# A change to a kernel

A Trainium2 kernel in Tile. Each change is traced through the code before it is run; then its result is given, and at the end why.

## The reference

~~~python
import numpy as np
import jax
import jax.numpy as jnp
def _softmax(x, axis=-1):
    return jax.nn.softmax(x, axis=axis)
def _gelu(x):
    return jax.nn.gelu(x, approximate=True)
def _silu(x):
    return jax.nn.silu(x)
def _sigmoid(x):
    return jax.nn.sigmoid(x)
def _layernorm(x, axis=-1, eps=1e-05):
    m = jnp.mean(x, axis=axis, keepdims=True)
    v = jnp.var(x, axis=axis, keepdims=True)
    return (x - m) / jnp.sqrt(v + eps)
def _scatter_add(tgt, idx, src, axis=0):
    return tgt.at[idx].add(src)
def _segment_sum(src, seg, n):
    return jax.ops.segment_sum(src, seg, n)
kernel_name = 'mk_seq_postln_d1_jaxref_r4_eff9ad'
def setup_inputs(seed: int=0):
    np.random.seed(seed)
    _w = jnp.asarray
    def _L0_attn_setup():
        import jax, jax.numpy as jnp
        import numpy as np
        import math
        def _alibi_slopes(n_heads):
            def pow2(n):
                start = 2 ** (-2 ** (-(math.log2(n) - 3)))
                return [start ** i for i in range(n)]
            if math.log2(n_heads).is_integer():
                slopes = pow2(n_heads)
            else:
                closest = 2 ** math.floor(math.log2(n_heads))
                slopes = pow2(closest) + _alibi_slopes(2 * closest).tolist()[0::2][:n_heads - closest]
            return np.asarray(slopes, dtype=np.float32)
        key = jax.random.key(seed)
        ks = jax.random.split(key, 4)
        B, L, D = (2, 512, 256)
        s = 1.0 / math.sqrt(D)
        return {'x': jax.random.normal(ks[0], (B, L, D), jnp.float32), 'Wqkv': jax.random.normal(ks[1], (D, 3 * D), jnp.float32) * s, 'bqkv': jnp.zeros((3 * D,), jnp.float32), 'Wout': jax.random.normal(ks[2], (D, D), jnp.float32) * s, 'bout': jnp.zeros((D,), jnp.float32)}
    _L0_attn_in = _L0_attn_setup()
    def _L0_ffn_setup():
        import math
        import jax, jax.numpy as jnp
        import numpy as np
        NUM_EXPERTS = 8
        TOP_K = 2
        CAPACITY_FACTOR = 1.0
        B, S, H, I = (4, 512, 256, 1024)
        key = jax.random.key(seed)
        k_x, k_rw, k_wi, k_wo = jax.random.split(key, 4)
        x = jax.random.normal(k_x, (B, S, H), dtype=jnp.float32)
        lim = math.sqrt(6.0 / (H + NUM_EXPERTS))
        router_w = jax.random.uniform(k_rw, (NUM_EXPERTS, H), minval=-lim, maxval=lim, dtype=jnp.float32)
        router_b = jnp.zeros((NUM_EXPERTS,), dtype=jnp.float32)
        experts_inter = jax.random.normal(k_wi, (NUM_EXPERTS - 1, H, I), dtype=jnp.float32) / math.sqrt(H)
        experts_out = jax.random.normal(k_wo, (NUM_EXPERTS - 1, I, H), dtype=jnp.float32) / math.sqrt(I)
        return {'x': x, 'router_w': router_w, 'router_b': router_b, 'experts_inter': experts_inter, 'experts_out': experts_out}
    _L0_ffn_in = _L0_ffn_setup()
    _d = {'L0_attn_x': _L0_attn_in['x'], 'L0_attn_Wqkv': _L0_attn_in['Wqkv'], 'L0_attn_bqkv': _L0_attn_in['bqkv'], 'L0_attn_Wout': _L0_attn_in['Wout'], 'L0_attn_bout': _L0_attn_in['bout'], 'L0_ffn_router_w': _L0_ffn_in['router_w'], 'L0_ffn_router_b': _L0_ffn_in['router_b'], 'L0_ffn_experts_inter': _L0_ffn_in['experts_inter'], 'L0_ffn_experts_out': _L0_ffn_in['experts_out']}
    _x0 = _d['L0_attn_x']
    _d['L0_attn_x'] = jax.random.normal(jax.random.fold_in(jax.random.key(seed), 1), (2, 2048, 256), dtype=_x0.dtype)
    del _x0
    return _d
def reference(L0_attn_x, L0_attn_Wqkv, L0_attn_bqkv, L0_attn_Wout, L0_attn_bout, L0_ffn_router_w, L0_ffn_router_b, L0_ffn_experts_inter, L0_ffn_experts_out):
    def _L0_attn_ref(x, Wqkv, bqkv, Wout, bout):
        import jax, jax.numpy as jnp
        import numpy as np
        import math
        def _alibi_slopes(n_heads):
            def pow2(n):
                start = 2 ** (-2 ** (-(math.log2(n) - 3)))
                return [start ** i for i in range(n)]
            if math.log2(n_heads).is_integer():
                slopes = pow2(n_heads)
            else:
                closest = 2 ** math.floor(math.log2(n_heads))
                slopes = pow2(closest) + _alibi_slopes(2 * closest).tolist()[0::2][:n_heads - closest]
            return np.asarray(slopes, dtype=np.float32)
        n_heads = 16
        B, L, D = x.shape
        head_dim = D // n_heads
        qkv = (x @ Wqkv + bqkv).reshape(B, L, 3, n_heads, head_dim)
        q, k, v = (qkv[:, :, 0], qkv[:, :, 1], qkv[:, :, 2])
        scores = jnp.einsum('bqhd,bkhd->bhqk', q, k) / math.sqrt(head_dim)
        pos = jnp.arange(L)
        bias = -jnp.abs(pos[None, :] - pos[:, None]).astype(jnp.float32)
        slopes = jnp.asarray(_alibi_slopes(n_heads))
        scores = scores + slopes[None, :, None, None] * bias[None, None]
        probs = jax.nn.softmax(scores, axis=-1)
        out = jnp.einsum('bhqk,bkhd->bqhd', probs, v).reshape(B, L, D)
        return out @ Wout + bout
    def _L0_ffn_ref(x, router_w, router_b, experts_inter, experts_out):
        import math
        import jax, jax.numpy as jnp
        import numpy as np
        NUM_EXPERTS = 8
        TOP_K = 2
        CAPACITY_FACTOR = 1.0
        B, S, H, I = (4, 512, 256, 1024)
        batch, seq, hidden = x.shape
        n_exp = router_w.shape[0]
        n_tok = batch * seq
        cap = math.ceil(n_tok / n_exp * CAPACITY_FACTOR)
        logits = jnp.einsum('bsh,eh->bse', x, router_w) + router_b
        weights_flat = jax.nn.softmax(logits, axis=-1).reshape(n_tok, n_exp)
        x_flat = x.reshape(n_tok, hidden)
        topk_vals, topk_idx = jax.lax.top_k(weights_flat, TOP_K)
        rows = jnp.arange(n_tok)[:, None]
        topk_flat = jnp.zeros_like(weights_flat).at[rows, topk_idx].set(topk_vals)
        routing_mask = (topk_flat > 0).astype(jnp.int32)
        noop_w = topk_flat[:, -1]
        noop_mask = routing_mask[:, -1].astype(x.dtype)
        expert_w = topk_flat[:, :-1]
        expert_mask = routing_mask[:, :-1]
        sorted_indices = jnp.argsort(-expert_mask, axis=0)[:cap]
        sorted_mask = jnp.take_along_axis(expert_mask, sorted_indices, axis=0)
        used_idx = (sorted_indices * sorted_mask).reshape(-1)
        inputs = x_flat[used_idx] * sorted_mask.reshape(-1).astype(x.dtype)[:, None]
        inputs = inputs.reshape(cap, n_exp - 1, hidden)
        in_w = jnp.take_along_axis(expert_w, sorted_indices, axis=0)
        h = jax.nn.relu(jnp.einsum('ceh,ehi->cei', inputs, experts_inter))
        out = jnp.einsum('cei,eih->ceh', h, experts_out) * in_w[..., None]
        combined = jnp.zeros_like(x_flat).at[used_idx].add(out.reshape(-1, hidden))
        combined = combined + x_flat * (noop_w * noop_mask)[:, None]
        return combined.reshape(batch, seq, hidden)
    x = L0_attn_x
    x = _layernorm(x + _L0_attn_ref(x, L0_attn_Wqkv, L0_attn_bqkv, L0_attn_Wout, L0_attn_bout), axis=-1)
    x = _layernorm(x + _L0_ffn_ref(x, L0_ffn_router_w, L0_ffn_router_b, L0_ffn_experts_inter, L0_ffn_experts_out), axis=-1)
    return x
_drawn_inputs = setup_inputs
def setup_inputs(seed=0):
    import zlib
    import numpy as np
    out = dict(_drawn_inputs(seed))
    spreads = {'L0_attn_bqkv': (0.0, 0.1), 'L0_attn_bout': (0.0, 0.1), 'L0_ffn_router_b': (0.0, 0.1)}
    factors = {}
    for name, (base, spread) in spreads.items():
        noise = np.random.default_rng([zlib.crc32(name.encode()), seed]).standard_normal(out[name].shape)
        drawn = base * np.exp(spread * noise) if base else spread * noise
        out[name] = jnp.asarray(drawn.astype(out[name].dtype))
    for name, factor in factors.items():
        out[name] = (out[name] * factor).astype(out[name].dtype)
    return out
~~~

## The kernel

This version passes the check below. Parts that the changes do not touch are left out, as marked.

~~~python
import math
from contextlib import ExitStack
import numpy as np
import concourse.bass as bass
import concourse.tile as tile
from concourse import mybir
from concourse._compat import with_exitstack
from concourse.bass_types import dram_disjoint_views
from concourse.bass_types import dram_disjoint_views
F32 = mybir.dt.float32
F32R = mybir.dt.float32r
I32 = mybir.dt.int32
U32 = mybir.dt.uint32
AF = mybir.ActivationFunctionType
ALU = mybir.AluOpType
AX = mybir.AxisListType
P = 128
B, L, D = 2, 2048, 256
H, HD = 16, 16
G = 4
HG = H // G
NT = B * L // P
TB = L // P
QB = 512
NQB = L // QB
NE, CAP, FF = 7, 512, 1024
NX = NE + 1
NSLOT = NE * CAP
NTOK = B * L
ROW = D + NE + 1
EPS = 1e-5
SMALL_SCORE, SMALL_V, ZERO_EXP, SHIFT = 20.0, 1e6, 104.0, 40.0
# ... lines 33 to 36 left out
def shape_constants():
# ... lines 38 to 41 left out
    for n in range(NQB):
        lo, hi = n * QB, (n + 1) * QB
        inside, before, behind = (pos >= lo) & (pos < hi), pos < lo, pos >= hi
# ... lines 45 to 52 left out
    for g in range(G):
        for j in range(HG):
            kscale[32 * j + 16, g] = 1
            kscale[32 * j + 17 : 32 * j + 32, g] = 4 * slopes[g * HG + j]
    p = np.arange(P)
    dist = -np.abs(128 * np.arange(4)[None, :, None] + p[:, None, None] - np.arange(QB)[None, None, :])
    heads = np.zeros((P, 32), np.float32)
    for j in range(HG):
        heads[32 * j : 32 * j + HD, j] = 1
    s = slopes.astype(np.float64)
    col = np.arange(NE_COLS) - E_ZERO
    c_e = np.exp(SHIFT - s[:, None, None] * np.abs(col[None, None, :] - p[None, :, None]))
    tb, ta = np.arange(12, 0, -1), np.arange(12)
    fb = np.exp(SHIFT - s * (P * tb[None, :, None] - p[:, None, None]))
    fa = np.exp(SHIFT - s * (P * ta[None, :, None] + p[:, None, None]))
    row = np.repeat(s.reshape(G, HG), 32, axis=1)[:, :, None]
    ql = np.arange(QB)[None, None, :]
    c_fq = np.stack([np.exp(-row * ql), np.exp(-row * (QB - ql))], axis=2)
    small = np.concatenate(
        [
# ... lines 73 to 77 left out
            np.tile(NX - np.arange(NX), (P, 1)),
            np.tile(CAP * np.arange(NX), (P, 1)),
            np.tile(np.arange(NX) < NE, (P, 1)),
            (NSLOT + p)[:, None],
            np.tile(P * np.arange(8), (P, 1)),
            P * np.arange(NT)[None, :] + p[:, None],
        ],
        axis=1,
    ).astype(np.float32)
    return {
        "c_q": np.tile(q1, (HG, 1)),
# ... lines 89 to 102 stand in the diff
    const = ctx.enter_context(tc.tile_pool(name="const", bufs=1))
    small = ctx.enter_context(tc.tile_pool(name="small", bufs=2))
    ps_st = ctx.enter_context(tc.tile_pool(name="ps_st", bufs=3, space=bass.MemoryType.PSUM))
    ps_acc = ctx.enter_context(tc.tile_pool(name="ps_acc", bufs=2, space=bass.MemoryType.PSUM))
    dram = ctx.enter_context(tc.tile_pool(name="dram", bufs=1, space=bass.MemoryType.DRAM))
    xbuf = dram.tile([NSLOT + 8 * P, ROW], F32, name="xbuf")
    xbuf_by = dram_disjoint_views(xbuf[:, :], 8)
    abuf = dram.tile([NTOK, D], F32, name="abuf")
    abuf_by = dram_disjoint_views(abuf[:, :], CAP // P)
    qd = [[[dram.tile([8, 2, HD, QB], F32, name=f"qd_{b}_{m}_{i}") for i in range(NQB)] for m in range(2)] for b in range(B)]
    kd = [[[dram.tile([8, 2, HD, 2, QB], F32, name=f"kd_{b}_{m}_{i}") for i in range(NQB)] for m in range(2)] for b in range(B)]
    vd = [[dram.tile([P, 4, D], F32, name=f"vd_{b}_{i}") for i in range(NQB)] for b in range(B)]
    def st_tile(name):
        return ps_st.tile([P, 2, QB], F32, tag="st", name=name)
# ... lines 117 to 123 stand in the diff
    p_xr = ctx.enter_context(tc.tile_pool(name="p_xr", bufs=1))
    pctx = ExitStack()
    p_x = pctx.enter_context(tc.tile_pool(name="p_x", bufs=2, side="right"))
    p_s = pctx.enter_context(tc.tile_pool(name="p_s", bufs=2, side="right"))
    p_s1 = pctx.enter_context(tc.tile_pool(name="p_s1", bufs=1, side="right"))
    actx = ExitStack()
    p_k = actx.enter_context(tc.tile_pool(name="p_k", bufs=3))
    p_q = actx.enter_context(tc.tile_pool(name="p_q", bufs=2))
    p_v = actx.enter_context(tc.tile_pool(name="p_v", bufs=2))
    p_e = actx.enter_context(tc.tile_pool(name="p_e", bufs=1))
    p_pr = actx.enter_context(tc.tile_pool(name="p_pr", bufs=6))
    p_t = actx.enter_context(tc.tile_pool(name="p_t", bufs=1))
    p_pair = actx.enter_context(tc.tile_pool(name="p_pair", bufs=4))
    def load_x(b, i):
# ... lines 138 to 158 stand in the diff
        nc.sync.dma_start(out=fk_sb, in_=c_fk)
        nc.sync.dma_start(out=cs, in_=c_small)
        nc.sync.dma_start(out=rb_sb, in_=rb.partition_broadcast(P))
        nc.sync.dma_start(out=rw_sb, in_=rw.rearrange("(c p) e -> p c e", p=P))
    def load_residual(i):
        xs = x_all[:, 4 * i : 4 * i + 4, 0:D]
        nc.sync.dma_start(out=xs, in_=xv[:, 4 * i : 4 * i + 4, :])
        nc.gpsimd.tensor_tensor(xs, xs, bo_sb.unsqueeze(1).to_broadcast([P, 4, D]), ALU.add)
# ... lines 167 to 179 stand in the diff
        at += n
        return cs[:, at - n : at]
    ident, ones, before = part(P), part(P), part(P)
    part(32 + G)
    rank, first_slot, computes = part(NX), part(NX), part(NX)
    spare, spare_of = part(1), part(8)
    token = part(NT)
    keep_w = const.tile([P, NT], F32, name="keep_w")
    base = const.tile([P, 5, NX], F32, name="base")
    bad = const.tile([1, 2], F32, name="bad")
    n2 = const.tile([P, B, 2, 2, NQB], F32, name="n2")
    vm = const.tile([P, B, NQB, 2], F32, name="vm")
    def rstd(var, n, name):
        nv = small.tile([P, n], F32, tag=f"nv{n}", name=f"nv_{name}")
        s0 = small.tile([P, n], F32, tag=f"s0{n}", name=f"s0_{name}")
        r0 = small.tile([P, n], F32, tag=f"r0{n}", name=f"r0_{name}")
# ... lines 196 to 200 left out
        for _ in range(3):
# ... lines 202 to 208 left out
    def project_qk(b, m, i, xb, queue=nc.sync):
        n0 = f"{b}_{m}_{i}"
        hi = p_s.tile([P, 2, QB], F32R, tag="hi", name=f"hi_{n0}")
        lo = p_s.tile([P, 2, QB], F32R, tag="lo", name=f"lo_{n0}")
        for a, dst in ((1, kd), (0, qd)):
            ps = st_tile(f"qk_{n0}_{a}")
            for c in range(2):
                nc.tensor.matmul(
# ... lines 217 to 223 stand in the diff
                    queue.dma_start(out=to, in_=half[:, a, :].bitcast(F32))
            yield 2
        sq = p_s1.tile([P, 2, QB], F32, tag="sq", name=f"sq_{n0}")
        hf = hi.bitcast(F32)
        nc.gpsimd.tensor_tensor(sq, hf, hf, ALU.mult)
        yield 6
        ps = st_tile(f"nrm_{n0}")
        for a in range(2):
            for c in range(4):
                nc.tensor.matmul(
                    ps[32 * c : 32 * c + 32, 0, a * P : (a + 1) * P],
                    blk,
                    sq[:, a, c * P : (c + 1) * P],
                    start=True,
                    stop=True,
                )
        nc.vector.tensor_reduce(
            n2[:, b, m, :, i], ps[:, 0, 0 : 2 * P].rearrange("p (a t) -> p a t", a=2), AX.X, ALU.max
        )
    def project_v(b, i, xb, keep=None, queue=nc.sync):
        vs = p_s.tile([P, 4, D], F32, tag="vs", name=f"vs_{b}_{i}")
        for h in range(2):
            ps = st_tile(f"v_{b}_{i}_{h}")
            for u in range(2):
                for c in range(2):
                    t = 2 * h + u
                    nc.tensor.matmul(
                        ps[:, 0, u * D : (u + 1) * D],
                        xb[:, c, t * P : (t + 1) * P],
                        wv_sb[:, c, :],
                        start=(c == 0),
# ... lines 255 to 269 stand in the diff
            keep(vs)
    def project_all(b):
        xb = load_x(b, 0)
        for i in range(NQB):
            xb_next = load_x(b, i + 1) if i + 1 < NQB else None
            yield 1
            for m in range(2):
                yield from project_qk(b, m, i, xb)
                yield 2
            yield from project_v(b, i, xb)
            yield 2
            xb = xb_next
    def find_flag():
        mx = small.tile([P, 2, B, 2], F32, tag="mx", name="mx")
        top = small.tile([P, 1], F32, tag="mxt", name="mxt")
        for a in range(2):
            nc.vector.tensor_reduce(mx[:, a, :, :], n2[:, :, :, a, :], AX.X, ALU.max)
        nc.vector.tensor_reduce(top, vm.rearrange("p b i h -> p (b i h)"), AX.X, ALU.max)
        yield 4
        ps = st_tile("flag_s")
        for a in range(2):
            nc.tensor.transpose(ps[0:4, a, 0:P], mx[:, a, :, :].rearrange("p b m -> p (b m)"), ident)
        nc.tensor.transpose(ps[0:1, 0, P : 2 * P], top, ident)
        by_head = small.tile([4, 2, 32], F32, tag="mxh", name="mxh")
        nc.vector.tensor_reduce(by_head, ps[0:4, :, 0:P].rearrange("p a (c h) -> p a h c", c=4), AX.X, ALU.max)
        nc.vector.tensor_tensor(by_head[:, 0, :], by_head[:, 0, :], by_head[:, 1, :], ALU.mult)
        high = small.tile([4, 1], F32, tag="mx4", name="mx4")
        nc.vector.tensor_reduce(high, by_head[:, 0, :], AX.X, ALU.max)
# ... lines 298 to 304 stand in the diff
        nc.vector.tensor_reduce(two[:, 1:2], ps[0:1, 0, 0:4], AX.X, ALU.max)
        one = small.tile([1, 1], F32, tag="one", name="one")
        nc.vector.tensor_reduce(one, two, AX.X, ALU.max)
        nc.vector.tensor_scalar(bad[:, 0:1], one, 1.0, None, ALU.is_gt)
    def reach(g, hp):
        return int((2 * SMALL_SCORE + ZERO_EXP) / slopes[4 * g + 2 * hp + 1]) + 1
    def pieces(g, hp, n):
        r = reach(g, hp)
# ... lines 313 to 315 left out
        if g == 0:
            tiles = [4 * n + 1] + [t for t in range(TB) if t != 4 * n + 1]
            for t in tiles:
# ... lines 319 to 322 left out
                if q0 < q1:
                    found.append(("E", t, q0, q1))
            return found
        for d in range(1, 4 * n + 1):
            q1 = min(QB, up(r - P * (d - 1)))
            if q1 > 0:
                found.append(("B", 4 * n - d, 0, q1))
        partial = [f for f in found if f[3] < QB]
        found = [f for f in found if f[3] == QB]
        after = []
        for d in range(TB - 4 * n - 4):
            q0 = max(0, down(QB + P * d - r))
            if q0 < QB:
                after.append(("A", 4 * n + 4 + d, q0, QB))
# ... lines 337 to 339 left out
    def bins(found):
        made, fill = [[]], 0
        for kind, t, q0, q1 in found:
            if fill and (fill == QB or q1 - q0 == QB and kind != "E"):
                made.append([])
                fill = 0
            while q0 < q1:
                if fill == QB:
                    made.append([])
                    fill = 0
                w = min(q1 - q0, QB - fill)
                made[-1].append((kind, t, q0, q0 + w, fill))
                fill += w
# ... lines 353 to 355 left out
    ready = []
    waiting = []
    def later(gen, wait=0):
        waiting.append([step + wait, gen])
    def pump():
        for w in waiting:
            if w[0] <= step:
                try:
                    wait = next(w[1])
                except StopIteration:
                    waiting.remove(w)
                    return
                if wait is not None:
                    w[0] = step + wait
                    return
    def finish(gen):
        for w in [w for w in waiting if w[1] is gen]:
            waiting.remove(w)
        for _ in gen:
            pass
    def project_out(b, m, n, at_t):
        ps = st_tile(f"o_{b}_{m}_{n}").rearrange("p a (u e) -> p (a u) e", e=D)
        for u in range(4):
            nc.tensor.matmul(ps[:, u, :], at_t[:, u * P : (u + 1) * P], wo_sb[:, m, :], start=True, stop=True)
        xs = x_all[:, b * TB + 4 * n : b * TB + 4 * n + 4, 0:D]
        nc.vector.tensor_tensor(xs, ps, xs, ALU.add)
        if m == 1:
            yield from route(b, n)
        yield 0
    def unit_tiles(b, g):
        ks = [p_k.tile([P, L], F32R, tag="k", name=f"k_{b}_{g}_{hp}") for hp in range(2)]
        return ks, p_v.tile([P, TB, HG * HD], F32, tag="vu", name=f"vu_{b}_{g}")
# ... lines 388 to 394 stand in the diff
    def load_values(b, g, i, vu):
        nc.sync.dma_start(
            out=vu[:, 4 * i : 4 * i + 4, :], in_=vd[b][i][:, :, g * HG * HD : (g + 1) * HG * HD]
        )
    def load_unit(b, g):
        ks, vu = unit_tiles(b, g)
        for i in range(NQB):
            load_keys(b, g, i, ks)
        for i in range(NQB):
            load_values(b, g, i, vu)
# ... lines 405 to 422 stand in the diff
        v4 = vu.rearrange("p t (j d) -> p t j d", j=HG)
        if g == 0:
            nc.gpsimd.tensor_copy(va[:, :, :, 0:HD], v4)
            nc.gpsimd.memset(va[:, :, :, HD:32], 1.0)
            return va
        parts = []
        if n:
            parts.append((0, 4 * n, fk_sb[:, 0, 12 - 4 * n : 12, HG * g : HG * g + HG]))
        if n < NQB - 1:
            parts.append((4 * n + 4, TB, fk_sb[:, 1, 0 : 12 - 4 * n, HG * g : HG * g + HG]))
        for t0, t1, f in parts:
            fb = f.unsqueeze(3).to_broadcast([P, t1 - t0, HG, HD])
            nc.gpsimd.tensor_tensor(va[:, t0:t1, :, 0:HD], v4[:, t0:t1], fb, ALU.mult)
            nc.gpsimd.tensor_copy(va[:, t0:t1, :, HD:32], fb)
        d = slice(4 * n, 4 * n + 4)
        nc.gpsimd.tensor_copy(va[:, d, :, 0:HD], v4[:, d])
        nc.gpsimd.memset(va[:, d, :, HD:32], 1.0)
# ... lines 440 to 442 left out
    def add_values(s):
        blk_, made = s
        n_most = max(len(b_) for _, b_, _ in made)
        for idx in range(n_most):
            for hp, bin_, pr in made:
# ... lines 448 to 450 left out
                for jj in range(2):
                    j = 2 * hp + jj
                    key = (kind, j)
                    blk_["left"][key] -= q1 - q0
                    nc.tensor.matmul(
                        blk_["acc"](kind)[32 * j : 32 * j + 32, q0:q1],
                        blk_["va"][:, t, j, :],
                        pr[:, jj, c0 : c0 + q1 - q0],
# ... lines 459 to 465 left out
    def block(b, g, n, ks, va, e_t, f_t, q_t):
# ... lines 467 to 470 left out
        for hp in range(2):
# ... lines 472 to 512 left out
        for i in range(max(len(p_) for p_ in packed)):
            made = []
            for hp in range(2):
# ... lines 516 to 530 left out
                pr = p_pr.tile([P, 2, QB], F32, tag="pr", name=f"pr_{n0}_{i}_{hp}")
# ... lines 532 to 544 left out
    def route(b, n):
        last = (b, n) == (B - 1, NQB - 1)
# ... lines 547 to 561 left out
        ps = st_tile(f"rt_{n0}")
# ... lines 563 to 567 left out
        xr = p_xr.tile([P, 4, ROW], F32, tag="xr", name=f"xr_{n0}").rearrange("p u d -> p (u d)")[:, 0 : 2 * QB].rearrange("p (c l) -> p c l", c=2)
# ... lines 569 to 593 left out
        top, tot = thin("top"), thin("tot")
# ... lines 595 to 624 left out
        kept = p_xr.tile([P, 4, ROW], F32, tag="xr", name=f"kept_{n0}")[:, :, 0:D]
# ... lines 626 to 632 left out
        ps = st_tile(f"cnt_{n0}")
# ... lines 634 to 650 left out
        slot_i = p_rt.tile([P, 2, 4], U32, tag="slot", name=f"slot_{n0}")
        for k in range(2):
            nc.vector.tensor_tensor(tmp, hot[k], pos, ALU.mult)
            nc.vector.tensor_reduce(top, tmp, AX.X, ALU.add)
            nc.vector.scalar_tensor_tensor(
                tot, top, 0.0, spare_of[:, 4 * k : 4 * k + 4], ALU.is_ge, ALU.mult
            )
            nc.vector.scalar_tensor_tensor(slot_i[:, k, :], top, spare, tot, ALU.add, ALU.add)
        for u in range(4):
            for k in range(2):
                nc.gpsimd.indirect_dma_start(
                    out=xbuf_by[4 * k + u],
                    out_offset=bass.IndirectOffsetOnAxis(ap=slot_i[:, k, u : u + 1], axis=0),
# ... lines 664 to 666 left out
        if (b, n) == (B - 1, NQB - 2):
            one = small.tile([1, 1], F32, tag="one", name="fill")
            nc.vector.tensor_reduce(one, base[0:1, 0, 0:NE], AX.X, ALU.min)
            nc.vector.tensor_scalar(bad[:, 1:2], one, float(CAP), None, ALU.is_lt)
            nc.vector.tensor_reduce(one, bad, AX.X, ALU.max)
            nc.vector.tensor_scalar(flag, one, 0.0, None, ALU.is_gt)
        routed.append((b, n))
    NC = FF // P
    def load_expert(e):
        w1_sb = p_w.tile([P, 2, FF], F32, tag="w1", name=f"w1_{e}")
        w2_sb = p_w.tile([P, NC, D], F32, tag="w2", name=f"w2_{e}")
        nc.sync.dma_start(out=w1_sb, in_=w1[e].rearrange("(c p) f -> p c f", p=P))
        nc.sync.dma_start(out=w2_sb, in_=w2[e].rearrange("(c p) d -> p c d", p=P))
        return w1_sb, w2_sb
    mctx = ExitStack()
    mctx.enter_context(tc.manual_schedule(engines={mybir.EngineType.PE, mybir.EngineType.Activation}))
    units = [(b, g, range(NQB)) for b in range(B) for g in range(G)]
    units[-3:] = [(1, g, n) for n in (range(NQB - 1), range(NQB - 1, NQB)) for g in (1, 2, 3)]
# ... lines 685 to 737 stand in the diff
        fs = None if f_t is None else (f_t[:, 0, :], f_t[:, 1, :])
# ... lines 739 to 752 stand in the diff
                if (nb, ng) == (0, 2):
                    finish(other_half)
                if (nb, ng) == (1, 0):
                    finish(second)
# ... lines 757 to 762 stand in the diff
        if (b, g) == (0, 1):
            later(second)
        if (b, g) == (0, G - 1):
            later(find_flag())
        if (b, g) == (1, 0):
            pctx.close()
            p_w = ctx.enter_context(tc.tile_pool(name="p_w", bufs=2, side="right"))
            expert_w = {0: load_expert(0)}
            p_x0 = ctx.enter_context(tc.tile_pool(name="p_x0", bufs=1, side="right"))
    while pending:
        add_values(pending.pop(0))
    while len(routed) < B * NQB - 1:
        step += 1
        pump()
    while len(waiting) > 1:
        step += 1
        pump()
    actx.close()
    p_f = ctx.enter_context(tc.tile_pool(name="p_f", bufs=2))
    p_y = ctx.enter_context(tc.tile_pool(name="p_y", bufs=4))
# ... lines 783 to 786 left out
    out_by = [out_rows] + dram_disjoint_views(out_rows, CAP // P - 1)
    def expert_x(e):
        xe = (p_f if e else p_x0).tile([P, CAP // P, ROW], F32, tag="xe", name=f"xe_{e}")
        nc.sync.dma_start(out=xe, in_=xbuf[e * CAP : (e + 1) * CAP, :].rearrange("(s p) d -> p s d", p=P))
        return xe
    def transpose_xe(e, xe):
        ps = st_tile(f"xep_{e}")
        for c in range(2):
            for s in range(CAP // P):
                nc.tensor.transpose(ps[:, c, s * P : (s + 1) * P], xe[:, s, c * P : (c + 1) * P], ident)
        xet = p_f.tile([P, 2, CAP], F32, tag="xet", name=f"xet_{e}")
# ... lines 798 to 833 left out
    rows, scales = {}, {}
# ... lines 835 to 936 left out
    while waiting:
# ... lines 938 to 941 left out
def general_path(ctx, tc, x, wq, wk, wv, wo, bq, bk, bv, bout, rw, rb, w1, w2, c_q, c_k, c_dist, c_small, out):
    nc = tc.nc
    slopes = alibi_slopes()
    const = ctx.enter_context(tc.tile_pool(name="g_const", bufs=1))
    small = ctx.enter_context(tc.tile_pool(name="g_small", bufs=2))
    ps_st = ctx.enter_context(tc.tile_pool(name="g_ps_st", bufs=3, space=bass.MemoryType.PSUM))
    ps_acc = ctx.enter_context(tc.tile_pool(name="g_ps_acc", bufs=2, space=bass.MemoryType.PSUM))
    dram = ctx.enter_context(tc.tile_pool(name="g_dram", bufs=1, space=bass.MemoryType.DRAM))
    xbuf = dram.tile([NSLOT + P, D], F32, name="gp_xbuf")
    ybuf = dram.tile([NSLOT + P, D], F32, name="gp_ybuf")
    def st_tile(name):
        return ps_st.tile([P, 2, QB], F32, tag="st", name=name)
# ... lines 954 to 960 left out
    wv_sb = const.tile([P, 2, D], F32, name="gp_wv_sb")
    wo_sb = const.tile([P, G, D], F32, name="gp_wo_sb")
# ... lines 963 to 975 left out
    bv_sb = const.tile([P, D], F32, name="gp_bv_sb")
    bo_sb = const.tile([P, D], F32, name="gp_bo_sb")
# ... lines 978 to 991 left out
    ident, ones, before = part(P), part(P), part(P)
# ... lines 993 to 1016 left out
    p_rt = ctx.enter_context(tc.tile_pool(name="g_p_rt", bufs=1))
    actx = ExitStack()
    p_xt = actx.enter_context(tc.tile_pool(name="g_p_xt", bufs=1))
    p_qk = actx.enter_context(tc.tile_pool(name="g_p_qk", bufs=2))
    p_pr = actx.enter_context(tc.tile_pool(name="g_p_pr", bufs=3))
    p_one = actx.enter_context(tc.tile_pool(name="g_p_one", bufs=1))
    xts = {}
    def transpose_x(b):
        xt = p_xt.tile([P, 2, L], F32, tag="xt", name=f"gp_xt_{b}")
# ... lines 1026 to 1036 left out
    def project(b, g):
        if g == 0:
            transpose_x(b)
        xt = xts[b]
# ... lines 1041 to 1055 left out
        ps = st_tile(f"gp_v_{n0}")
# ... lines 1057 to 1076 left out
    def shift(b, g, qt, kt):
        n0 = f"{b}_{g}"
        for t in range(TB):
# ... lines 1080 to 1103 left out
            top = small.tile([P, HG], F32, tag="top", name=f"gp_top_{n0}_{t}")
# ... lines 1105 to 1112 left out
    def attend(b, g, qt, kt, va, at_t, n):
        n0 = f"{b}_{g}_{n}"
        acc = ps_acc.tile([P, QB], F32, tag="acc", name=f"gp_acc_{n0}")
        for t in range(TB):
            for hp in range(2):
# ... lines 1118 to 1137 left out
                pr = p_pr.tile([P, 2, QB], F32, tag="pr", name=f"gp_pr_{n0}_{t}_{hp}")
# ... lines 1139 to 1156 left out
    def route(b):
# ... lines 1158 to 1165 left out
        for i in range(TB // 4):
# ... lines 1167 to 1173 left out
            xr = p_rt.tile([P, 2, QB], F32, tag="xr", name=f"gp_xr_{b}_{i}")
# ... lines 1175 to 1200 left out
        top, tot = thin("top"), thin("tot")
# ... lines 1202 to 1224 left out
        ps = st_tile(f"gp_cnt_{b}")
# ... lines 1226 to 1286 left out
    for e in range(NE):
        w1_sb = p_w.tile([P, 2, FF], F32, tag="w1", name=f"gp_w1_{e}")
        w2_sb = p_w.tile([P, NC, D], F32, tag="w2", name=f"gp_w2_{e}")
# ... lines 1290 to 1293 left out
        ps = st_tile(f"gp_xep_{e}")
# ... lines 1295 to 1315 left out
        ps = st_tile(f"gp_y_{e}").rearrange("p a (u d) -> p (a u) d", d=D)
# ... lines 1317 to 1321 left out
        ye = p_f.tile([P, CAP // P, D], F32, tag="ye", name=f"gp_ye_{e}")
        nc.scalar.copy(ye, ps)
        nc.sync.dma_start(out=ybuf[e * CAP : (e + 1) * CAP, :].rearrange("(s p) d -> p s d", p=P), in_=ye)
    of = out.rearrange("b (t p) d -> p (b t) d", p=P)
    p_y = ctx.enter_context(tc.tile_pool(name="g_p_y", bufs=8))
    for i in range(NT // 4):
        mv = small.tile([P, 4, 2], F32, tag="mv2", name=f"gp_mv2_{i}")
        for u in range(4):
# ... lines 1330 to 1332 left out
            for k in range(2):
                y = p_y.tile([P, D], F32, tag="y", name=f"gp_y_{t}_{k}")
                nc.gpsimd.indirect_dma_start(
# ... lines 1336 to 1338 left out
                    in_offset=bass.IndirectOffsetOnAxis(ap=slot_i[:, t, k : k + 1], axis=0),
                )
                ys.append(y)
# ... lines 1342 to 1344 left out
            st6 = small.tile([P, 6], F32, tag="st6", name=f"gp_st6o_{t}")
            nc.vector.bn_stats(st6, xs)
            nc.vector.bn_aggr(mv[:, u, :], st6)
        rs = rstd(mv[:, :, 1], 4, f"ln2_{i}")
        for u in range(4):
            xs = x_all[:, 4 * i + u, :]
            nc.vector.tensor_scalar(xs, xs, mv[:, u, 0:1], rs[:, u : u + 1], ALU.subtract, ALU.mult)
        nc.sync.dma_start(out=of[:, 4 * i : 4 * i + 4, :], in_=x_all[:, 4 * i : 4 * i + 4, :])
# ... lines 1353 to 1358 stand in the diff
    a = {k: np.asarray(v) for k, v in inputs.items()}
    wqkv, bqkv = a["L0_attn_Wqkv"], a["L0_attn_bqkv"]
    wo = np.ascontiguousarray(heads_apart(a["L0_attn_Wout"].T).T)
    arrays = {
        "x": a["L0_attn_x"],
# ... lines 1364 to 1371 stand in the diff
        "wo": wo.reshape(G, P, D).transpose(1, 0, 2).reshape(P, G * D),
        "wod": a["L0_attn_Wout"].reshape(2, 2, HG, HD, D).transpose(2, 1, 3, 0, 4).reshape(P, 2 * D),
        "bq": heads_apart(bqkv[:D]).reshape(G, P).T,
        "bk": heads_apart(bqkv[D : 2 * D]).reshape(G, P).T,
        "bv": bqkv[2 * D :],
        "bout": a["L0_attn_bout"],
        "rw": a["L0_ffn_router_w"].T,
        "rb": a["L0_ffn_router_b"],
        "w1": a["L0_ffn_experts_inter"],
        "w2": a["L0_ffn_experts_out"],
        **shape_constants(),
    }
    arrays = {k: np.ascontiguousarray(v) for k, v in arrays.items()}
# ... lines 1385 to 1394 stand in the diff
        tc.strict_bb_all_engine_barrier()
        need = nc.values_load(flag[0:1, 0:1], min_val=0, max_val=1)
        with tc.If(need > 0):
            general_path(tc, **general, out=out)
    r = run_bass_kernel_spmd(nc, [{f"in_{k}": v for k, v in arrays.items()}], core_ids=[0])
    return r.results[0]["out_0"]
~~~

## The check

Each version is built for the chip and then run in the instruction-level simulator with its race detector on. The run must end, and the outputs must be finite and agree with the reference within bounds. A version can fail by a data race, a semaphore race, a deadlock, NaN or inf, wrong values, a read of memory that it has not written, or a refusal by the build. The simulator fills memory that was never written with NaN and refuses most reads of bytes that still belong to an earlier tile. Tile gives a tile its slot at its first write; tiles of one tag take their slots in the order in which the code first writes them, while other ready work may be reordered; a deadlock over slots is found when the kernel is built.

## Change 1, to the kernel above

~~~diff
--- before.py
+++ after.py
@@ -89,14 +89,13 @@
         "c_k": np.tile(k1, (HG, 1)),
         "c_dist": dist.astype(np.float32).reshape(P, 4 * QB),
         "c_small": small,
-        "c_blk": (p[:, None] // HD == np.arange(32)[None, :]).astype(np.float32),
         "c_e": c_e.astype(np.float32),
         "c_fk": np.stack([fb, fa], axis=1).astype(np.float32),
         "c_fq": c_fq.astype(np.float32),
     }
 @with_exitstack
 def fast_path(
-    ctx, tc, x, xt, wq, wk, wv, wo, bq, bk, bv, bout, rw, rb, w1, w2, c_small, c_blk, c_e, c_fk, c_fq, flag, out
+    ctx, tc, x, xt, w0, first, wq, wk, wv, wo, bout, rw, rb, w1, w2, c_small, c_e, c_fk, c_fq, flag, out
 ):
     nc = tc.nc
     slopes = alibi_slopes()
@@ -117,7 +116,7 @@
     wqk_sb = const.tile([P, 2, 2, D], F32, name="wqk_sb")
     wv_sb = const.tile([P, 2, D], F32, name="wv_sb")
     wo_sb = const.tile([P, 2, D], F32, name="wo_sb")
-    bqk_sb = const.tile([P, 2, 2], F32, name="bqk_sb")
+    first_sb = const.tile([P, first.shape[1]], F32, name="first_sb")
     cs = const.tile([P, c_small.shape[1]], F32, name="cs")
     x_all = const.tile([P, NT, ROW], F32, name="x_all")
     p_rt = ctx.enter_context(tc.tile_pool(name="p_rt", bufs=2))
@@ -138,21 +137,26 @@
         xb = p_x.tile([P, 2, QB], F32, tag="xb", name=f"xb_{b}_{i}")
         nc.sync.dma_start(out=xb, in_=xt[b].rearrange("(c p) l -> p c l", p=P)[:, :, i * QB : (i + 1) * QB])
         return xb
-    xbs = [load_x(0, 0), load_x(0, 1)]
-    for a, w, bias in ((1, wk, bk), (0, wq, bq)):
-        nc.scalar.dma_start(out=wqk_sb[:, a, :, :], in_=w.rearrange("(c p) m -> p c m", p=P))
-        nc.scalar.dma_start(out=bqk_sb[:, a, :], in_=bias)
-    nc.scalar.dma_start(out=wv_sb, in_=wv.rearrange("(c p) m -> p c m", p=P))
-    bv_sb = const.tile([P, D], F32, name="bv_sb")
-    nc.scalar.dma_start(out=bv_sb, in_=bv.partition_broadcast(P))
-    blk = const.tile([P, 32], F32, name="blk")
-    nc.scalar.dma_start(out=blk, in_=c_blk)
+    w0_sb = p_xr.tile([P, 4 * ROW], F32, tag="xr", name="w0_sb")[:, 0 : 8 * P].rearrange(
+        "p (c h a m) -> p c h a m", c=2, h=2, a=2
+    )
+    nc.scalar.dma_start(out=first_sb, in_=first)
+    nc.scalar.dma_start(out=w0_sb, in_=w0.rearrange("(c p) (h a m) -> p c h a m", p=P, h=2, a=2))
+    xbs = [load_x(0, 0)]
+    nc.sync.dma_start(out=wqk_sb[:, 1, :, :], in_=wk.rearrange("(c p) m -> p c m", p=P))
+    xbs.append(load_x(0, 1))
+    nc.sync.dma_start(out=wqk_sb[:, 0, :, :], in_=wq.rearrange("(c p) m -> p c m", p=P))
+    nc.sync.dma_start(out=wv_sb, in_=wv.rearrange("(c p) m -> p c m", p=P))
+    bqk_sb = first_sb[:, 6:10].rearrange("p (a m) -> p a m", a=2)
+    bv_sb = first_sb[:, 10:12]
+    blk = first_sb[:, 12:44]
     fk_sb = const.tile([P, 2, 12, H], F32, name="fk_sb")
     bo_sb = const.tile([P, D], F32, name="bo_sb")
     rb_sb = const.tile([P, NX], F32, name="rb_sb")
     rw_sb = const.tile([P, 2, NX], F32, name="rw_sb")
-    fill = p_xr.tile([P, 4, ROW], F32, tag="xr", name="fill")
+    fill = []
     xv = x.rearrange("b (t p) d -> p (b t) d", p=P)
+    last = {}
     def load_rest():
         nc.sync.dma_start(out=bo_sb, in_=bout.partition_broadcast(P))
         nc.sync.dma_start(out=wo_sb, in_=wo.rearrange("p (m e) -> p m e", m=2))
@@ -167,13 +171,22 @@
         nc.gpsimd.tensor_copy(x_all[:, 4 * i : 4 * i + 4, D + NE].bitcast(U32), token[:, 4 * i : 4 * i + 4])
     def clear_slots():
         for e in range(NE):
-            nc.sync.dma_start(out=xbuf[e * CAP : (e + 1) * CAP, :].rearrange("(s p) d -> p s d", p=P), in_=fill)
+            nc.sync.dma_start(out=xbuf[e * CAP : (e + 1) * CAP, :].rearrange("(s p) d -> p s d", p=P), in_=fill[0])
         nc.sync.dma_start(
-            out=abuf[NTOK - QB : NTOK, :].rearrange("(s p) d -> p s d", p=P), in_=fill[:, :, 0:D]
+            out=abuf[NTOK - QB : NTOK, :].rearrange("(s p) d -> p s d", p=P), in_=fill[0][:, :, 0:D]
         )
+    def whole_bias():
+        yield 0
+        rows = p_pr.tile([P, 2, QB], F32, tag="pr", name="bv_rows")[:, :, 0:P]
+        nc.vector.tensor_copy(rows, bv_sb.unsqueeze(2).to_broadcast([P, 2, P]))
+        ps = st_tile("bo")
+        for m in range(2):
+            nc.tensor.matmul(ps[:, 0, 0:D], rows[:, m, :], wo_sb[:, m, :], start=(m == 0), stop=(m == 1))
+        nc.vector.tensor_tensor(bo_sb, ps[:, 0, 0:D], bo_sb, ALU.add)
     def make_fill():
-        nc.gpsimd.memset(fill, 0.0)
-        nc.gpsimd.tensor_copy(fill[:, :, D + NE].bitcast(U32), token[:, NT - 4 : NT])
+        fill.append(p_xr.tile([P, 4, ROW], F32, tag="xr", name="fill"))
+        nc.gpsimd.memset(fill[0], 0.0)
+        nc.gpsimd.tensor_copy(fill[0][:, :, D + NE].bitcast(U32), token[:, NT - 4 : NT])
     at = 0
     def part(n):
         nonlocal at
@@ -217,7 +230,10 @@
                     ps[:, 0, :], wqk_sb[:, a, c, m * P : (m + 1) * P], xb[:, c, :], start=(c == 0), stop=(c == 1)
                 )
             bias = bqk_sb[:, a, m : m + 1]
-            nc.vector.tensor_scalar(hi[:, a, :], ps[:, 0, :], bias, None, ALU.add)
+            if (b, m) == (0, 0):
+                nc.scalar.activation(hi[:, a, :], ps[:, 0, :], AF.Identity, bias=bias)
+            else:
+                nc.vector.tensor_scalar(hi[:, a, :], ps[:, 0, :], bias, None, ALU.add)
             nc.vector.scalar_tensor_tensor(lo[:, a, :], ps[:, 0, :], bias, hi[:, a, :].bitcast(F32), ALU.add, ALU.subtract)
             for r, half in enumerate((hi, lo)):
                 for to in (dst[b][m][i][:, c, :, r, :] for c in range(2)) if a else (dst[b][m][i][:, r, :, :],):
@@ -255,15 +271,14 @@
                         stop=(c == 1),
                     )
             vh = vs[:, 2 * h : 2 * h + 2, :]
-            nc.vector.tensor_tensor(
-                vh,
-                ps[:, 0, :].rearrange("p (u d) -> p u d", d=D),
-                bv_sb.unsqueeze(1).to_broadcast([P, 2, D]),
-                ALU.add,
-            )
-            nc.vector.tensor_reduce(
-                vm[:, b, i, h : h + 1], vh.rearrange("p u d -> p (u d)"), AX.X, ALU.max, apply_absolute_value=True
-            )
+            vf, top = vh.rearrange("p u d -> p (u d)"), vm[:, b, i, h : h + 1]
+            if b == 0:
+                nc.scalar.copy(vf, ps[:, 0, :])
+                nc.scalar.activation(ps[:, 0, :], ps[:, 0, :], AF.Square, accum_out=top)
+            else:
+                nc.vector.tensor_copy(vf, ps[:, 0, :])
+                nc.vector.tensor_reduce(top, vf, AX.X, ALU.max, apply_absolute_value=True)
+                nc.gpsimd.tensor_tensor(top, top, top, ALU.mult)
             yield 2
         queue.dma_start(out=vd[b][i], in_=vs)
         if keep is not None:
@@ -298,7 +313,7 @@
         nc.vector.tensor_scalar(high, high, 0.99 / (4 * SMALL_SCORE) ** 2 / 0.98, None, ALU.mult)
         two = small.tile([1, 2], F32, tag="two", name="two")
         nc.vector.tensor_reduce(two[:, 0:1], ps[0:1, 0, P : 2 * P], AX.X, ALU.max)
-        nc.vector.tensor_scalar(two[:, 0:1], two[:, 0:1], 1.0 / SMALL_V, None, ALU.mult)
+        nc.vector.tensor_scalar(two[:, 0:1], two[:, 0:1], 1.0 / SMALL_V**2, None, ALU.mult)
         yield 4
         ps = st_tile("flag_t")
         nc.tensor.transpose(ps[0:1, 0, 0:4], high, ident[0:4, 0:4])
@@ -388,7 +403,7 @@
     def load_keys(b, g, i, ks, queue=nc.sync):
         for hp in range(2):
             h0 = 4 * (g % 2) + 2 * hp
-            queue.dma_start(
+            last["k"] = queue.dma_start(
                 out=ks[hp][:, i * QB : (i + 1) * QB].bitcast(F32),
                 in_=kd[b][g // 2][i][h0 : h0 + 2].rearrange("h i d r c -> (h i d r) c"),
             )
@@ -405,18 +420,23 @@
         return ks, vu
     def load_tables(b, g, queue=nc.sync):
         e = p_e.tile([P, HG, NE_COLS], F32, tag="e", name=f"e_{b}_{g}")
-        queue.dma_start(out=e, in_=c_e[HG * g : HG * g + HG].rearrange("h p x -> p h x"))
+        for j in range(0, HG, 2 if queue is nc.scalar else HG):
+            hs = slice(j, j + (2 if queue is nc.scalar else HG))
+            queue.dma_start(out=e[:, hs, :], in_=c_e[HG * g : HG * g + HG][hs].rearrange("h p x -> p h x"))
         f = None
         if g:
             f = p_e.tile([P, 2, QB], F32, tag="f", name=f"f_{b}_{g}")
-            nc.sync.dma_start(out=f, in_=c_fq[g])
+            with tc.issue_after(last["q"].ins):
+                nc.sync.dma_start(out=f, in_=c_fq[g])
         return e, f
     def load_q(b, g, n, queue=nc.sync):
         q = p_q.tile([P, 2, QB], F32R, tag="q", name=f"q_{b}_{g}_{n}")
         for hp in range(2):
             h0 = 4 * (g % 2) + 2 * hp
             rows = qd[b][g // 2][n][h0 : h0 + 2].rearrange("h r d c -> (h r d) c")
-            queue.dma_start(out=q[:, hp, :].bitcast(F32), in_=rows.unsqueeze(1).to_broadcast([64, 2, QB]))
+            last["q"] = queue.dma_start(
+                out=q[:, hp, :].bitcast(F32), in_=rows.unsqueeze(1).to_broadcast([64, 2, QB])
+            )
         return q
     def values(b, g, n, vu):
         va = p_v.tile([P, TB, HG, 32], F32, tag="va", name=f"va_{b}_{g}_{n}")
@@ -685,53 +705,98 @@
     ks, vu = unit_tiles(0, 0)
     va_first = p_v.tile([P, TB, HG, 32], F32, tag="va", name="va_0_0_0")
     nc.gpsimd.memset(va_first[:, :, :, HD:32], 1.0)
-    def first_block(i):
-        queue = nc.sync if i else nc.scalar
-        gen = project_qk(0, 0, i, xbs[i], queue)
-        next(gen)
-        if i == 0:
-            first_tables.append(load_tables(0, 0, queue))
-        next(gen)
-        load_keys(0, 0, i, ks, queue)
-        if i == 0:
-            q_first.append(load_q(0, 0, 0, queue))
+    def early(hp):
+        ps = st_tile(f"qk0_{hp}")
+        for a in range(2):
+            for c in range(2):
+                nc.tensor.matmul(ps[:, a, :], w0_sb[:, c, hp, a, :], xbs[0][:, c, :], start=(c == 0), stop=(c == 1))
+        for a in range(2):
+            both = p_pr.tile([P, 2, QB], F32, tag="pr", name=f"both_{hp}_{a}")
+            nc.scalar.activation(
+                both[:, 0, :], ps[:, a, :], AF.Identity, bias=first_sb[:, 2 * hp + a : 2 * hp + a + 1]
+            )
+            nc.vector.tensor_copy(both[:, 1, :].bitcast(F32R), both[:, 0, :])
+            nc.vector.scalar_tensor_tensor(
+                q_first[:, hp, :] if a else ks[hp][:, 0:QB],
+                both[:, 1, :],
+                first_sb[:, 4 + a : 5 + a],
+                both[:, 0, :],
+                ALU.mult,
+                ALU.add,
+            )
+    def first_values(i):
         def keep(vs):
             nc.gpsimd.tensor_copy(
                 va_first[:, 4 * i : 4 * i + 4, :, 0:HD],
                 vs[:, :, 0 : HG * HD].rearrange("p t (j d) -> p t j d", j=HG),
             )
-        for _ in project_v(0, i, xbs[i], keep, queue):
+        for _ in project_v(0, i, xbs[i], keep):
             pass
-        xbs.append(load_x(0, (i + 2) % NQB))
-        ready.append(i)
-        return gen
-    def other_blocks(gen):
-        for i in range(2, NQB):
+    def next_x():
+        if len(xbs) < 2 * NQB:
+            xbs.append(load_x(0, len(xbs) % NQB))
+    def first_blocks():
+        one = project_qk(0, 0, 1, xbs[1])
+        next(one)
+        load_keys(0, 0, 1, ks)
+        yield 0
+        first_values(0)
+        yield 0
+        next(one)
+        yield 0
+        first_values(1)
+        ready.append(1)
+        yield 0
+        nought = project_qk(0, 0, 0, xbs[0])
+        for _ in range(2):
+            next(nought)
             yield 0
-            nxt_gen = first_block(i)
-            yield 0
+        next_x()
+        next_x()
+        for gen in (one, nought):
             for _ in gen:
                 yield 0
-            gen = nxt_gen
+        gen = iter(())
+        for i in range(2, NQB):
+            two = project_qk(0, 0, i, xbs[i])
+            next(two)
+            yield 0
+            next(two)
+            load_keys(0, 0, i, ks)
+            yield 0
+            first_values(i)
+            next_x()
+            ready.append(i)
+            for _ in gen:
+                yield 0
+            gen = two
         for _ in gen:
             yield 0
+        yield from whole_bias()
         for i in range(NQB):
             yield 1
             yield from project_qk(0, 1, i, xbs[NQB + i])
-            if i + 2 < NQB:
-                xbs.append(load_x(0, i + 2))
+            next_x()
             yield 3
-    q_first, first_tables = [], []
-    gen0 = first_block(0)
-    gen1 = first_block(1)
-    for _ in gen0:
-        pass
-    load_rest()
+    still = p_pr.tile([P, 2, QB], F32, tag="pr", name="still")
+    nc.vector.memset(still, 0.0)
+    for i in range(3):
+        nc.tensor.matmul(st_tile(f"still_{i}")[:, 0, :], still[:, 1, 0:P], still[:, 0, :], start=True, stop=True)
+    tiny = small.tile([1, 1], F32, tag="one", name="tiny")
+    nc.scalar.activation(tiny, still[0:1, 0, 0:1], AF.Exp)
+    q_first = p_q.tile([P, 2, QB], F32R, tag="q", name="q_0_0_0")
+    first_tables = load_tables(0, 0, nc.scalar)
+    for hp in range(2):
+        early(hp)
+    ready.append(0)
     nc.vector.memset(base, 0.0)
+    other_half = first_blocks()
+    next(other_half)
+    later(other_half)
+    with tc.issue_after(last["k"].ins):
+        load_rest()
     make_fill()
-    loaded = (ks, vu), first_tables[0], q_first[0]
-    other_half = other_blocks(gen1)
-    later(other_half)
+    loaded = (ks, vu), first_tables, q_first
     second = project_all(1)
     for u, (b, g, blocks) in enumerate(units):
         (ks, vu), (e_t, f_t), q_t = loaded
@@ -739,14 +804,17 @@
         va = va_first if u == 0 else None
         for n in blocks:
             if u in (1, 2):
-                load_residual(NQB * (u - 1) + n)
-            while u == 0 and len(ready) < min(n + 2, NQB):
+                with tc.issue_after(last["q"].ins):
+                    load_residual(NQB * (u - 1) + n)
+            while u == 0 and n and len(ready) < min(n + 2, NQB):
                 pump()
             if u == 1 and n == 2:
                 clear_slots()
             if g or va is None:
                 va = values(b, g, n, vu)
-            if n + 1 in blocks:
+            if u == 0 and n + 1 in blocks:
+                q_next = None
+            elif n + 1 in blocks:
                 q_next = load_q(b, g, n + 1)
             elif u + 1 < len(units):
                 nb, ng, nblocks = units[u + 1]
@@ -757,6 +825,10 @@
                 nxt = load_unit(nb, ng)
                 q_next = load_q(nb, ng, nblocks[0])
             block(b, g, n, ks, va, e_t, fs, q_t)
+            if q_next is None:
+                while len(ready) < n + 2:
+                    pump()
+                q_next = load_q(b, g, n + 1)
             q_t = q_next
         if u + 1 < len(units):
             loaded = nxt, load_tables(nb, ng), q_next
@@ -1353,6 +1425,24 @@
 def heads_apart(a):
     a = a.reshape(*a.shape[:-1], H, HD)
     return np.concatenate([a, np.zeros_like(a)], axis=-1).reshape(*a.shape[:-2], H * 32)
+def first_operands(wqkv, bqkv):
+    p = np.arange(P)
+    cols = [2 * HD * hp + HD * (p // 64) + p % 32 // 2 + D * a for hp in range(2) for a in (1, 0)]
+    bv = bqkv[2 * D :].reshape(2, 2, HG, HD).transpose(2, 1, 3, 0).reshape(P, 2)
+    return {
+        "w0": np.concatenate([wqkv[:, c] for c in cols], axis=1),
+        "first": np.concatenate(
+            [
+                np.stack([bqkv[c] for c in cols], axis=1),
+                np.stack([-(p % 2), -(p // 32 % 2)], axis=1),
+                bqkv[:D].reshape(2, P).T,
+                bqkv[D : 2 * D].reshape(2, P).T,
+                bv,
+                p[:, None] // HD == np.arange(32)[None, :],
+            ],
+            axis=1,
+        ).astype(np.float32),
+    }
 def kernel(**inputs):
     import concourse.bacc as bacc
     from concourse.bass_utils import run_bass_kernel_spmd
@@ -1364,8 +1454,7 @@
         "xt": a["L0_attn_x"].transpose(0, 2, 1),
         "wqd": wqkv[:, :D],
         "wkd": wqkv[:, D : 2 * D],
-        "bqd": bqkv[:D].reshape(2, P).T,
-        "bkd": bqkv[D : 2 * D].reshape(2, P).T,
+        **first_operands(wqkv, bqkv),
         "wq": heads_apart(wqkv[:, :D]),
         "wk": heads_apart(wqkv[:, D : 2 * D]),
         "wv": wqkv[:, 2 * D :],
@@ -1385,10 +1474,10 @@
     nc = bacc.Bacc("TRN2", target_bir_lowering=False, num_devices=1)
     args = {k: nc.dram_tensor(f"in_{k}", v.shape, F32, kind="ExternalInput").ap() for k, v in arrays.items()}
     out = nc.dram_tensor("out_0", (B, L, D), F32, kind="ExternalOutput").ap()
-    fast = {k: v for k, v in args.items() if k not in ("wq", "wk", "wo", "bq", "bk", "c_q", "c_k", "c_dist")}
-    for k in ("wq", "wk", "wo", "bq", "bk"):
+    fast = {k: v for k, v in args.items() if k not in ("wq", "wk", "wo", "bq", "bk", "bv", "c_q", "c_k", "c_dist")}
+    for k in ("wq", "wk", "wo"):
         fast[k] = fast.pop(k + "d")
-    general = {k: v for k, v in args.items() if k not in ("xt", "wqd", "wkd", "wod", "bqd", "bkd", "c_blk", "c_e", "c_fk", "c_fq")}
+    general = {k: v for k, v in args.items() if k not in ("xt", "wqd", "wkd", "wod", "w0", "first", "c_e", "c_fk", "c_fq")}
     with tile.TileContext(nc) as tc, tc.tile_pool(name="flags", bufs=1) as flags:
         flag = flags.tile([1, 1], I32, name="flag")
         fast_path(tc, **fast, flag=flag, out=out)
~~~

### Trace

1. The hunks, in order.
 - Constants and signature: `c_blk`, `bq`, `bk`, `bv` go; `w0`, `first` come. `first_sb` replaces `bqk_sb`.
 - Start: `w0_sb` in tag "xr" (p_xr, one slot); `bqk_sb`, `bv_sb`, `blk` become views of `first_sb`; `fill` becomes a list.
 - `whole_bias` (tag "pr", one "st", writes `bo_sb`); `make_fill` allocates late.
 - `project_qk`: ScalarE writes `hi` when (b, m) = (0, 0). `project_v`: no bias, squared magnitude into `vm`. `find_flag`: 1/SMALL_V**2.
 - `load_keys`, `load_q` record `last`; `load_tables` is split and ordered.
 - Main: `early`, `first_values`, `first_blocks`, warm-up matmuls, deferred `q_next`.
 - Host: `first_operands` and the argument filters.

2. Arguments. `fast` drops wq, wk, wo, bq, bk, bv, c_q, c_k, c_dist and renames wqd, wkd, wod. What remains is x, xt, w0, first, wq, wk, wv, wo, bout, rw, rb, w1, w2, c_small, c_e, c_fk, c_fq, which is the new signature. `general` drops the new names and keeps bq, bk, bv. No name is lost.

3. Columns of `first`: 4 + 2 + 2 + 2 + 2 + 32 = 44. `[:, 6:10]` is bq then bk, matching a = 0 for q and a = 1 for k. `[:, 10:12]` is bv and `[:, 12:44]` is the old c_blk. All come from one DMA before any read. SBUF falls (176 B against 16 + 1024 + 128), so no sum is needed.

4. `w0_sb`: 4*ROW = 4*264 = 1056 words, of which 1024 are used, 2*2*2*128. Does `fill` overtake it in the single slot? Its first write, the memset in `make_fill`, comes after both `early` calls in the code, and every read of `w0_sb` is in `early`. `clear_slots` reads `fill[0]` at u == 1, n == 2, after `make_fill`, and the route tiles of that tag come later. Closed.

5. Does `early` form the same rows as the DRAM trip? For keys, "(h i d r c)" gives h = p//64, i = p//32%2, d = p%32//2, r = p%2. `cols` takes 2*HD*hp + HD*(p//64) + p%32//2, the same head and d. The multiplier `first_sb[:, 4]` is -(p%2): r = 0 gives the value, r = 1 gives value minus rounded value, which is lo. For q, 64 rows doubled give h = p//64, r = p//32%2, d = p%32//2; column 5 is -(p//32%2). The a order (1, 0) in `cols` puts k at index 0, and `q_first ... if a else ks` agrees. Operands: ScalarE and VectorE access PSUM and SBUF with fp32, and the `scalar_tensor_tensor` inputs are both SBUF from partition 0. Legal.

6. PSUM use: st is 3 slots of 2 banks, acc 2 banks, total 8. `still_0..2` fill the three st slots and nobody reads them; each is released after its matmul, so `qk0_0` follows. `still` is memset first, and `tiny` reads it.

7. Block 0 now starts with `ready` = [0]. Does it touch missing keys? The slopes are 0.7071**i, so `reach` gives 204 for hp 0 (slope 0.707) and 408 for hp 1 (0.354). Tile 7 starts at 896 - 408 = 488 < 512 and tile 8 at 616, so tiles 0 to 7 are used. Keys 0..511 come from `early`; 512..1023 from `load_keys(0, 0, 1, ks)`, run by `next(other_half)` before the block. Block 1 reaches 1023 + 408 = 1431, in key block 2, and waits for three entries.

8. Are block 0's values emitted before use? The first pump runs `first_values(0)`, the third `first_values(1)`. Tiles 4 to 7 lie behind four earlier tiles: about 1648 columns for hp 0 and 2048 for hp 1, hence bins 3 and 4. `add_values` takes from `pending`, so it lags. The place of `pump` inside `block` is left out; with one pump per bin, three pumps precede bin 3's values. Nothing printed contradicts it.

9. Does the wait loop spin? Up to the fourth `ready.append`, `first_blocks` yields only 0, so `w[0] <= step` holds at once. The loop after block 0 stops at two entries; n = 1 pumps to three, n = 2 to four. `load_q(0, 0, n + 1)` follows the second `next` of that block's generator, so qd is written earlier in the code. For n = 3 the elif branch sets `q_next`, so None is not carried.

10. `xb`, two slots: `next_x` first runs after nought's second `next`, when both m = 0 projections and both `first_values` have read xbs[0] and xbs[1]. Loads then go 2, 3, 4, 5, 6, 7, each after its predecessor's last reader. `second` starts only after `finish(other_half)`. `hi`/`lo`, two slots: one and nought finish before i = 2, and two_2 finishes after hi_3 with no third open. Closed.

11. The bias moved out of v: probabilities sum to one, so bv @ Wout is the missing term. `bv` transposed to (j, gg, d, m) matches `wod`'s (j, gg, d), m, e, and `rows` broadcast over 128 columns yields the same row on every partition. Does `load_residual` read `bo_sb` too soon? After `ready` holds 3, three more pumps reach the body: two generator tails and the `yield 0`. Blocks 2 and 3 of unit 0 have several bins each, and only then does u == 1 call `load_residual(0)`. `wo_sb` and `bo_sb` are loaded by `load_rest` before. Order holds given a pump per bin.

12. `bv_rows` takes a "pr" slot of six. PE order is manual, so with three pairs still pending at that pump the slot would wait for an `add_values` that comes later on PE: a cycle. With two pairs pending a slot is free, and its matmul follows immediately. The pending depth is in left-out lines, so this stays a risk, not a finding.

13. `project_v`, b = 0: `Square` in place in fp32 PSUM after `scalar.copy` on the same engine; a sum of squares bounds the squared maximum. For b = 1, GpSimd squares `top` in SBUF, so the PSUM ban is kept. The Trainium skill says ScalarE may read and write PSUM in 4-byte dtypes. The threshold is squared too. Every `vm` entry is written.

14. `issue_after`: `last["k"]` is the sync DMA of key block 1, needing only first_sb, wqk and xbs[1], none loaded by `load_rest`. `last["q"]` is set by `load_q(0, 0, 1)` before `load_tables(0, 1)` and before u == 1. Edges point to earlier instructions; slot waits aside, no cycle.

15. No certain fault was met. The riskiest access is the "pr" slot of `bv_rows`, then values used in block 0; `ready`, `pending` and the order of `yield`s support both. The forecast is a pass, with a slot deadlock as the chief alternative.

Verdict before the run: it passes the check (chance of passing: 73 in 100).

### Result

The version passed the check.

## Why change 1 passed

A near version produced NaN or inf:

~~~text
NonfiniteError: qd_0_0_1_76 has 65536 nan elements, 100%
~~~

From that version to this one:

~~~diff
--- before.py
+++ after.py
@@ -813,5 +813,7 @@
             if g or va is None:
                 va = values(b, g, n, vu)
-            if n + 1 in blocks:
+            if u == 0 and n + 1 in blocks:
+                q_next = None
+            elif n + 1 in blocks:
                 q_next = load_q(b, g, n + 1)
             elif u + 1 < len(units):
@@ -824,4 +826,8 @@
                 q_next = load_q(nb, ng, nblocks[0])
             block(b, g, n, ks, va, e_t, fs, q_t)
+            if q_next is None:
+                while len(ready) < n + 2:
+                    pump()
+                q_next = load_q(b, g, n + 1)
             q_t = q_next
         if u + 1 < len(units):
~~~

The easiest break is the q operand of block 1. The near version calls `q_next = load_q(b, g, n + 1)` before `block`. At u = 0, n = 0 that reads `qd[0][0][1]`. By then `next(other_half)` has only reached `next(one)`, the a = 1 pass, which fills kd. The a = 0 pass that writes qd runs at the second `next(one)`, two pumps later, and `while u == 0 and n and ...` skips its wait at n = 0.

A DRAM read that stands earlier in the code than its write gets no dependency on that write. The rule that such bytes are NaN is the check's own.

The message fits: `qd_0_0_1` is b = 0, m = 0, i = 1, and 64 × 2 × 512 = 65536 is exactly the broadcast read of one `hp`, all of it NaN.

Here `q_next = None` defers the load. After `block`, `while len(ready) < n + 2` lets `load_q(b, g, n + 1)` run only once `ready.append(1)` has run, which follows both `next(one)` calls. For n = 1 and 2 the earlier wait already asked for 3 and 4 entries, so among unit 0's loads only the first was exposed.

On a chip. No chip run of this version is shown, and a pass in the simulator leaves that open.

The trace in hindsight. The forecast was right. Step 9 decided it: "`load_q(0, 0, n + 1)` follows the second `next` of that block's generator, so qd is written earlier in the code" is the line that the near version lacks. Step 15 nevertheless ranked `bv_rows` and block 0's values as riskier and did not name the q load. Steps 8, 11 and 12 rested on left-out lines: where `pump` stands inside `block`, how pieces are rounded, and how many pairs are pending. The pass settles that the build found no slot cycle at `bv_rows` and that the values and `bo_sb` were written before use in the simulator.

To carry over. When a prologue is turned into a generator that is pumped during the first block, check for each prefetch of a DRAM scratch tile that the `next` call which writes it has run earlier in the code, above all on the trip where the wait is skipped.
